# Rebalancing the motif-term products between the vector and GpSimd engines in the nine-shift pipeline

A Trainium2 kernel in raw Bass, reviewed for correctness before it was run.

## The reference

~~~python
import numpy as np
import jax
import jax.numpy as jnp
def _softmax(x, axis=-1):
    return jax.nn.softmax(x, axis=axis)
def _gelu(x):
    return jax.nn.gelu(x, approximate=True)
def _silu(x):
    return jax.nn.silu(x)
def _sigmoid(x):
    return jax.nn.sigmoid(x)
def _layernorm(x, axis=-1, eps=1e-05):
    m = jnp.mean(x, axis=axis, keepdims=True)
    v = jnp.var(x, axis=axis, keepdims=True)
    return (x - m) / jnp.sqrt(v + eps)
def _scatter_add(tgt, idx, src, axis=0):
    return tgt.at[idx].add(src)
def _segment_sum(src, seg, n):
    return jax.ops.segment_sum(src, seg, n)
kernel_name = 'mk_conv_preact_d2_conv_nhwc192_r2_d35baf'
def setup_inputs(seed: int=0):
    np.random.seed(seed)
    _w = jnp.asarray
    def _rec_inputs():
        import jax
        import jax.numpy as jnp
        _gk = jax.random.key(seed)
        x = -0.0002221 + 1 * jax.random.normal(jax.random.fold_in(_gk, 1), (2, 128, 128, 96), jnp.float32)
        return x
    x = _rec_inputs()
    def _L0_conv_setup():
        import jax, jax.numpy as jnp
        import numpy as np
        DN = ('NHWC', 'HWIO', 'NHWC')
        def _mdta(x, w_qkv, b_qkv, w_dw, b_dw, temperature, w_out, b_out):
            B, H, W, C = x.shape
            heads = temperature.shape[1]
            c = C // heads
            qkv = jax.lax.conv_general_dilated(x, w_qkv, (1, 1), 'SAME', dimension_numbers=DN) + b_qkv
            qkv = jax.lax.conv_general_dilated(qkv, w_dw, (1, 1), 'SAME', dimension_numbers=DN, feature_group_count=3 * C) + b_dw
            q, k, v = jnp.split(qkv, 3, axis=-1)
            def to_heads(t):
                return t.reshape(B, H * W, heads, c).transpose(0, 2, 3, 1)
            q, k, v = (to_heads(q), to_heads(k), to_heads(v))
            q = q / jnp.maximum(jnp.linalg.norm(q, axis=-1, keepdims=True), 1e-12)
            k = k / jnp.maximum(jnp.linalg.norm(k, axis=-1, keepdims=True), 1e-12)
            attn = jnp.einsum('bhcn,bhdn->bhcd', q, k) * temperature
            attn = jax.nn.softmax(attn, axis=-1)
            out = jnp.einsum('bhcd,bhdn->bhcn', attn, v)
            out = out.transpose(0, 3, 1, 2).reshape(B, H, W, C)
            out = jax.lax.conv_general_dilated(out, w_out, (1, 1), 'SAME', dimension_numbers=DN) + b_out
            return out
        key = jax.random.key(seed)
        ks = jax.random.split(key, 5)
        B, H, W, C = (2, 128, 128, 96)
        heads = 4
        x = jax.random.normal(ks[0], (B, H, W, C), dtype=jnp.float32)
        w_qkv = jax.random.normal(ks[1], (1, 1, C, 3 * C), dtype=jnp.float32) * 0.05
        b_qkv = jnp.zeros((3 * C,), dtype=jnp.float32)
        w_dw = jax.random.normal(ks[2], (3, 3, 1, 3 * C), dtype=jnp.float32) * 0.05
        b_dw = jnp.zeros((3 * C,), dtype=jnp.float32)
        temperature = jnp.ones((1, heads, 1, 1), dtype=jnp.float32)
        w_out = jax.random.normal(ks[3], (1, 1, C, C), dtype=jnp.float32) * 0.05
        b_out = jnp.zeros((C,), dtype=jnp.float32)
        return {'x': x, 'w_qkv': w_qkv, 'b_qkv': b_qkv, 'w_dw': w_dw, 'b_dw': b_dw, 'temperature': temperature, 'w_out': w_out, 'b_out': b_out}
    _L0_conv_all = _L0_conv_setup()
    _L0_conv_in = {k: v for k, v in _L0_conv_all.items() if k in ('w_qkv', 'b_qkv', 'w_dw', 'b_dw', 'temperature', 'w_out', 'b_out')}
    del _L0_conv_all
    def _L1_conv_setup():
        import jax, jax.numpy as jnp
        import numpy as np
        G = 16
        K = 3
        key = jax.random.key(seed)
        feature = jax.random.normal(key, (2, 64, 96, 96), dtype=jnp.float32)
        return {'feature': feature}
    _L1_conv_all = _L1_conv_setup()
    _L1_conv_in = {k: v for k, v in _L1_conv_all.items() if k in ()}
    del _L1_conv_all
    return {'x': x, 'L0_conv_w_qkv': _L0_conv_in['w_qkv'], 'L0_conv_b_qkv': _L0_conv_in['b_qkv'], 'L0_conv_w_dw': _L0_conv_in['w_dw'], 'L0_conv_b_dw': _L0_conv_in['b_dw'], 'L0_conv_temperature': _L0_conv_in['temperature'], 'L0_conv_w_out': _L0_conv_in['w_out'], 'L0_conv_b_out': _L0_conv_in['b_out']}
def reference(x, L0_conv_w_qkv, L0_conv_b_qkv, L0_conv_w_dw, L0_conv_b_dw, L0_conv_temperature, L0_conv_w_out, L0_conv_b_out):
    import jax
    import jax.numpy as jnp
    def _L0_conv_ref(x, w_qkv, b_qkv, w_dw, b_dw, temperature, w_out, b_out):
        import jax, jax.numpy as jnp
        import numpy as np
        DN = ('NHWC', 'HWIO', 'NHWC')
        def _mdta(x, w_qkv, b_qkv, w_dw, b_dw, temperature, w_out, b_out):
            B, H, W, C = x.shape
            heads = temperature.shape[1]
            c = C // heads
            qkv = jax.lax.conv_general_dilated(x, w_qkv, (1, 1), 'SAME', dimension_numbers=DN) + b_qkv
            qkv = jax.lax.conv_general_dilated(qkv, w_dw, (1, 1), 'SAME', dimension_numbers=DN, feature_group_count=3 * C) + b_dw
            q, k, v = jnp.split(qkv, 3, axis=-1)
            def to_heads(t):
                return t.reshape(B, H * W, heads, c).transpose(0, 2, 3, 1)
            q, k, v = (to_heads(q), to_heads(k), to_heads(v))
            q = q / jnp.maximum(jnp.linalg.norm(q, axis=-1, keepdims=True), 1e-12)
            k = k / jnp.maximum(jnp.linalg.norm(k, axis=-1, keepdims=True), 1e-12)
            attn = jnp.einsum('bhcn,bhdn->bhcd', q, k) * temperature
            attn = jax.nn.softmax(attn, axis=-1)
            out = jnp.einsum('bhcd,bhdn->bhcn', attn, v)
            out = out.transpose(0, 3, 1, 2).reshape(B, H, W, C)
            out = jax.lax.conv_general_dilated(out, w_out, (1, 1), 'SAME', dimension_numbers=DN) + b_out
            return out
        return _mdta(x, w_qkv, b_qkv, w_dw, b_dw, temperature, w_out, b_out)
    def _L1_conv_ref(feature):
        import jax, jax.numpy as jnp
        import numpy as np
        G = 16
        K = 3
        B, C, H, W = feature.shape
        Cg = C // G
        Hm, Wm = (H - K + 1, W - K + 1)
        L = Hm * Wm
        slices = [feature[:, :, ki:ki + Hm, kj:kj + Wm] for ki in range(K) for kj in range(K)]
        patches = jnp.stack(slices, axis=2)
        motif = patches.reshape(B, G, Cg * 9, L).reshape(B, G, 9, Cg, L)
        gram = jnp.einsum('bgjcl,bgjdl->bgjcd', motif, motif)
        sq = jnp.einsum('bgjcl,bgjcl->bgjc', motif, motif)
        d2 = sq[..., :, None] + sq[..., None, :] - 2.0 * gram
        eye = jnp.eye(Cg, dtype=bool)
        d2 = jnp.where(eye, jnp.inf, d2)
        nn_idx = jnp.argmin(d2, axis=-1)
        u_max = jnp.max(nn_idx, axis=-1)
        c_max = jnp.sum(nn_idx == u_max[..., None], axis=-1).astype(feature.dtype)
        motif_nn = jnp.take_along_axis(motif, u_max[..., None, None], axis=3)
        term = jnp.floor(motif * motif_nn * c_max[..., None, None] / Cg)
        batch_mask = (jnp.arange(B) != 0).astype(feature.dtype).reshape(B, 1, 1, 1, 1)
        out_ser = motif * batch_mask + term
        ser2 = out_ser.reshape(B, G, 9 * Cg, L).reshape(B, G, Cg, 9, Hm, Wm)
        out = jnp.zeros((B, G, Cg, H, W), feature.dtype)
        for k in range(K * K):
            ki, kj = (k // K, k % K)
            out = out.at[:, :, :, ki:ki + Hm, kj:kj + Wm].add(ser2[:, :, :, k])
        return out.reshape(B, C, H, W)
    def _gn(v, G=32, eps=1e-05):
        B_, H_, W_, C_ = v.shape
        g = v.reshape(B_, H_, W_, G, C_ // G)
        m = jnp.mean(g, axis=(1, 2, 4), keepdims=True)
        s = jnp.var(g, axis=(1, 2, 4), keepdims=True)
        return ((g - m) / jnp.sqrt(s + eps)).reshape(v.shape)
    def _ln_c(v, eps=1e-06):
        m = jnp.mean(v, axis=-1, keepdims=True)
        s = jnp.var(v, axis=-1, keepdims=True)
        return (v - m) / jnp.sqrt(s + eps)
    def _ln_t(v, eps=1e-05):
        m = jnp.mean(v, axis=-1, keepdims=True)
        s = jnp.var(v, axis=-1, keepdims=True)
        return (v - m) / jnp.sqrt(s + eps)
    def _to_tokens(v):
        B_, H_, W_, C_ = v.shape
        return v.reshape(B_, H_ * W_, C_)
    def _from_tokens(t, like):
        return t.reshape(like.shape)
    x = x + _L0_conv_ref(_gn(x), L0_conv_w_qkv, L0_conv_b_qkv, L0_conv_w_dw, L0_conv_b_dw, L0_conv_temperature, L0_conv_w_out, L0_conv_b_out)
    x = x + _L1_conv_ref(_gn(x))
    return x
_drawn_inputs = setup_inputs
def setup_inputs(seed=0):
    import zlib
    import numpy as np
    out = dict(_drawn_inputs(seed))
    spreads = {'L0_conv_b_qkv': (0.0, 0.289),
     'L0_conv_b_dw': (0.0, 0.1),
     'L0_conv_temperature': (1.0, 0.6),
     'L0_conv_b_out': (0.0, 0.1)}
    factors = {}
    for name, (base, spread) in spreads.items():
        noise = np.random.default_rng([zlib.crc32(name.encode()), seed]).standard_normal(out[name].shape)
        drawn = base * np.exp(spread * noise) if base else spread * noise
        out[name] = jnp.asarray(drawn.astype(out[name].dtype))
    for name, factor in factors.items():
        out[name] = (out[name] * factor).astype(out[name].dtype)
    return out
~~~

## The kernel before

This version passed the check below.

Parts that the change does not touch are left out, as marked.

~~~python
from contextlib import ExitStack
import concourse.bass as bass
from concourse import mybir
ALU = mybir.AluOpType
ACT = mybir.ActivationFunctionType
X = mybir.AxisListType.X
F32 = mybir.dt.float32
F16 = mybir.dt.float16
BF16 = mybir.dt.bfloat16
I32 = mybir.dt.int32
U32 = mybir.dt.uint32
P = 128
B, H, W, C = 2, 128, 128, 96
HEADS = 4
HC = C // HEADS
CV = C + 1
GN = 32
GC = C // GN
TAPS = [(dy, dx) for dy in range(3) for dx in range(3)]
WSCALE = 1024.0
PLANE = W * C
MG = 16
MC = 8
KK = 9
MR = MC * KK
HM, WM = W - 2, C - 2
ROUND = 1.5 * 2.0 ** 23
BIG = 1.0e30
TWO_ONES = 0x3C003C00
PADW = W + 2
XCR = C + 6
QROWS = 32
NQ = H // QROWS
# ... lines 34 to 82 left out
STACKS = 13
# ... lines 84 to 99 left out
def prepare(nc, k, ins, x, img, img_in):
    with ExitStack() as ctx:
        sb = lambda n, s, d: ctx.enter_context(nc.sbuf_tensor(n, s, d))
        sem = lambda n: ctx.enter_context(nc.semaphore(n))
# ... lines 104 to 111 left out
        ps_wv = ctx.enter_context(nc.psum_tensor("ps_wv", [C, 2, 512], F32))
# ... lines 113 to 201 left out
ATT_SEMS = ("stat_ready", "stat_summed", "stat_rooted", "a_dve", "padded", "ones_made", "ones_in", "turned",
# ... lines 203 to 205 left out
def attention(nc, b, k, x, img, x1_dram, x1_out, sems):
    UNITS = H // 4
    PAIRS = H // 2
    MOVES = 6
    with ExitStack() as ctx:
        sb = lambda n, s, d: ctx.enter_context(nc.sbuf_tensor(f"{n}{b}", s, d))
        psum = lambda n, s: ctx.enter_context(nc.psum_tensor(f"{n}{b}", s, F32))
# ... lines 213 to 301 left out
        def _(dve):
# ... lines 303 to 383 left out
            PER = QROWS // 4
# ... lines 385 to 537 left out
def motif_grams(nc, b, k, img, f_dram, x1_out, pick_dram, att_sems):
    with ExitStack() as ctx:
        sb = lambda n, s, d: ctx.enter_context(nc.sbuf_tensor(f"{n}{b}", s, d))
        psum = lambda n, s: ctx.enter_context(nc.psum_tensor(f"{n}{b}", s, F32))
        sem = lambda n: ctx.enter_context(nc.semaphore(f"{n}{b}"))
# ... lines 543 to 569 left out
        PER = 6
        Q = 4
# ... lines 572 to 597 left out
            sp.wait_ge(x1_out, 16 * Q)
            sp.wait_ge(f_out, 16 * Q)
        @block.gpsimd
        def _(pool):
            for q in range(1, Q):
                r = slice(32 * q, 32 * q + 32)
                pool.wait_ge(sub_done, q + 1)
                if q == 1:
                    pool.wait_ge(f_done, 1)
                fg = f[:, r, :].rearrange("p y (g j) -> p y g j", j=GC)
                nc.gpsimd.tensor_tensor(fg, fg, mom[:, 1, :].unsqueeze(1).unsqueeze(3)
                                        .to_broadcast([P, 32, GN, GC]), ALU.mult).then_inc(f_done, 1)
        @block.scalar
        def _(act):
            group_stats_root(nc, act, k, ps_s, mom, summed, rooted)
            def high(i, s, first):
                act.wait_ge(stage_in[s], i * 48 + 48)
                if not first:
                    act.wait_ge(main_done, i * 2 + (s - 1))
                nc.scalar.activation(by_shift(patches[s], 0), stage[s][0:HM], ACT.Copy).then_inc(hi_done, 1)
            def halve(i, s, first):
                act.wait_ge(main_done, i * 2 + (s + 1))
                if not first:
                    act.wait_ge(a_done, i * 2 + (s - 1))
                nc.scalar.activation(half[:, s, :], ps_a[s][0:MR, 0:MR], ACT.Copy, scale=0.5).then_inc(half_done, 1)
            def store(q):
                act.wait_ge(f_done, q + 1)
                r = slice(32 * q, 32 * q + 32)
                act.dma_start(by_planes(f_dram)[:, r, :], f[:, r, :]).then_inc(f_out, 16)
            high(0, 0, True)
            high(0, 1, True)
            store(0)
            for s in range(2):
                halve(0, s, True)
                high(1, s, False)
                store(s + 1)
            store(3)
            with act.Fori(1, MG // 2 - 1) as i:
                for s in range(2):
                    halve(i, s, False)
                    high(i + 1, s, False)
            for s in range(2):
                halve(MG // 2 - 1, s, False)
            for step, dst in enumerate((g_turn, g_all)):
                for j in range(3):
                    n = min(PER, MG - PER * j)
                    act.wait_ge(post_pe, 3 * step + j + 1)
                    nc.scalar.activation(dst[:, PER * j:PER * j + n, :],
                                         ps_t[j][0:MR, 0:n * MR].rearrange("p (g r) -> p g r", r=MR),
                                         ACT.Copy).then_inc(post_act, 1)
        @block.tensor
        def _(pe):
            group_stats_sums(nc, pe, k, part, ps_s, ready, summed)
            def grams(i, s, first):
                pe.wait_ge(lo_done, i * 2 + (s + 1))
                if not first:
                    pe.wait_ge(a_done, i * 2 + (s - 1))
                for w in range(WM):
                    cols = slice(3 * MC * w, 3 * MC * w + MR)
                    last = nc.tensor.matmul(ps_a[s][0:MR, 0:2 * MR], patches[s][0:HM, 0, cols],
                                            patches[s][0:HM, :, cols], start=(w == 0), stop=(w == WM - 1))
                last.then_inc(main_done, 1)
            grams(0, 0, True)
            grams(0, 1, True)
            with pe.Fori(1, MG // 2) as i:
                grams(i, 0, False)
                grams(i, 1, False)
            pe.wait_ge(a_done, MG)
            for g in range(MG):
                last = nc.tensor.matmul(ps_t[g // PER][0:MR, (g % PER) * MR:(g % PER) * MR + MR], g_half[:, g, :],
                                        k["order"][:, :], start=True, stop=True)
                if g % PER == PER - 1 or g == MG - 1:
                    last.then_inc(post_pe, 1)
            for g in range(MG):
                if g % PER == 0:
                    pe.wait_ge(post_act, g // PER + 1)
                out = ps_t[g // PER][0:MR, (g % PER) * MR:(g % PER) * MR + MR]
                nc.tensor.matmul(out, g_turn[:, g, :], k["order"][:, :], start=True, stop=False)
                last = nc.tensor.matmul(out, k["order"][:, :], g_turn[:, g, :], start=False, stop=True)
                if g % PER == PER - 1 or g == MG - 1:
                    last.then_inc(post_pe, 1)
            pe.wait_ge(pick_pe, 1)
            nc.tensor.matmul(ps_a[0][0:MR, 0:MG * MC], k["same_block"][:, :],
                             tmp[:].rearrange("p g d -> p (g d)"), start=True, stop=True).then_inc(post_pe, 1)
            pe.wait_ge(pick_pe, 2)
            nc.tensor.transpose(ps_a[1][0:MG, 0:MR], mn[:, :], k["ident"][0:MR, 0:MR]).then_inc(post_pe, 1)
        @block.vector
        def _(dve):
            c = Count(dve, own)
            group_stats(nc, dve, c, k["stats"], k["dev"], part, ps_s, mom, ready, summed, rooted)
            moment = lambda m: mom[:, m, :].unsqueeze(1).unsqueeze(3).to_broadcast([P, 32, GN, GC])
            for q in range(Q):
                r = slice(32 * q, 32 * q + 32)
                fg = f[:, r, :].rearrange("p y (g j) -> p y g j", j=GC)
                nc.vector.tensor_tensor(fg, img[:, r, :].rearrange("p y (g j) -> p y g j", j=GC), moment(0),
                                        ALU.subtract).then_inc(sub_done, 1)
                if q == 0:
                    dve.wait_ge(sub_done, 1)
                    nc.vector.tensor_tensor(fg, fg, moment(1), ALU.mult).then_inc(f_done, 1)
            def low(i, s):
                dve.wait_ge(hi_done, i * 2 + (s + 1))
                nc.vector.tensor_tensor(by_shift(patches[s], 1), stage[s][0:HM], by_shift(patches[s], 0),
                                        ALU.subtract).then_inc(lo_done, 1)
            def half_gram(i, s):
                dve.wait_ge(half_done, i * 2 + (s + 1))
                nc.vector.tensor_tensor(g_half[:, bass.ds(i * 2 + s, 1), :],
                                        ps_a[s][0:MR, MR:2 * MR].unsqueeze(1), half[:, s, :].unsqueeze(1),
                                        ALU.add).then_inc(a_done, 1)
            low(0, 0)
            low(0, 1)
            with dve.Fori(0, MG // 2 - 1) as i:
                for s in range(2):
                    half_gram(i, s)
                    low(i + 1, s)
            for s in range(2):
                half_gram(MG // 2 - 1, s)
            dve.wait_ge(post_act, 6)
            c.then_wait(nc.vector.tensor_tensor(g_all[:], g_all[:], k["same_block"][:, :].unsqueeze(1)
                                                .to_broadcast([MR, MG, MR]), ALU.mult))
            c.then_wait(nc.vector.tensor_reduce(blk[:], g_all[:].rearrange("p g (j d) -> p g d j", d=MC), X,
                                                ALU.add))
            own8 = k["own"][:, :].unsqueeze(1).to_broadcast([MR, MG, MC])
            iota8 = k["iota"][0:MR, 0:MC].unsqueeze(1).to_broadcast([MR, MG, MC])
            c.then_wait(nc.vector.tensor_tensor(tmp[:], blk[:], own8, ALU.mult))
            c.then_wait(nc.vector.tensor_reduce(sqc[:, :], tmp[:], X, ALU.add))
            dve.sem_inc(pick_pe, 1)
            dve.wait_ge(post_pe, 7)
            c.then_wait(nc.vector.tensor_tensor(d2[:], ps_a[0][0:MR, 0:MG * MC].rearrange("p (g d) -> p g d", d=MC),
                                                sqc[:, :].unsqueeze(2).to_broadcast([MR, MG, MC]), ALU.add))
            c.then_wait(nc.vector.scalar_tensor_tensor(d2[:], blk[:], -2.0, d2[:], ALU.mult, ALU.add))
            c.then_wait(nc.vector.tensor_scalar(tmp[:], own8, BIG, None, ALU.mult))
            c.then_wait(nc.vector.tensor_tensor(d2[:], d2[:], tmp[:], ALU.add))
            c.then_wait(nc.vector.tensor_reduce(mn[:, :], d2[:], X, ALU.min))
            c.then_wait(nc.vector.tensor_tensor(d2[:], d2[:], mn[:, :].unsqueeze(2).to_broadcast([MR, MG, MC]),
                                                ALU.is_equal))
            c.then_wait(nc.vector.tensor_scalar(tmp[:], iota8, -float(MC), None, ALU.add))
            c.then_wait(nc.vector.tensor_tensor(tmp[:], tmp[:], d2[:], ALU.mult))
            c.then_wait(nc.vector.tensor_reduce(mn[:, :], tmp[:], X, ALU.min))
            c.then_wait(nc.vector.tensor_scalar(mn[:, :], mn[:, :], float(MC), None, ALU.add))
            dve.sem_inc(pick_pe, 1)
            dve.wait_ge(post_pe, 8)
            c.then_wait(nc.vector.tensor_copy(nnt[:, :], ps_a[1][0:MG, 0:MR]))
            u, ge, cu, ku, kui, t1, t2, cm = (sel[:, j, :] for j in range(8))
            jj = k["iota"][0:MG, 0:KK]
            c.then_wait(nc.vector.tensor_reduce(u, nnt[:, :].rearrange("p (j d) -> p j d", d=MC), X, ALU.max))
            c.then_wait(nc.vector.tensor_tensor(eq2[:, :].rearrange("p (j d) -> p j d", d=MC),
                                                nnt[:, :].rearrange("p (j d) -> p j d", d=MC),
                                                u.unsqueeze(2).to_broadcast([MG, KK, MC]), ALU.is_equal))
            c.then_wait(nc.vector.tensor_reduce(cm, eq2[:, :].rearrange("p (j d) -> p j d", d=MC), X, ALU.add))
            c.then_wait(nc.vector.tensor_tensor(t1, u, jj, ALU.subtract))
            c.then_wait(nc.vector.tensor_scalar(ge, t1, 0.0, None, ALU.is_ge))
            c.then_wait(nc.vector.tensor_scalar(t1, t1, float(KK), None, ALU.add))
            c.then_wait(nc.vector.scalar_tensor_tensor(ku, ge, -float(KK), t1, ALU.mult, ALU.add))
            c.then_wait(nc.vector.scalar_tensor_tensor(cu, ge, -1.0, jj, ALU.add, ALU.add))
            c.then_wait(nc.vector.tensor_scalar(t1, ku, 3.0, None, ALU.is_ge))
            c.then_wait(nc.vector.tensor_scalar(t2, ku, 6.0, None, ALU.is_ge))
            c.then_wait(nc.vector.tensor_tensor(kui, t1, t2, ALU.add))
            c.then_wait(nc.vector.scalar_tensor_tensor(t1, kui, float(C - 3), ku, ALU.mult, ALU.add))
            c.then_wait(nc.vector.scalar_tensor_tensor(t2, cu, float(PLANE), t1, ALU.mult, ALU.add))
            c.then_wait(nc.vector.tensor_scalar(offs[:, :], t2, k["group_base"][0:MG, :], None,
                                                ALU.add))
            dve.sem_inc(picks, 1)
            c.then_wait(nc.vector.tensor_scalar(cm, cm, 1.0 / MC, None, ALU.mult))
            dve.sem_inc(picks, 1)
def motif_terms(nc, b, k, x, f_dram, x1_dram, pick_dram, out):
    R = 16
    N = H // R
    SLOTS = 4
    NR = R + 2
    BR = 4
    PRODS, RNDS = 4, 3
    with ExitStack() as ctx:
        sb = lambda n, s, d: ctx.enter_context(nc.sbuf_tensor(f"{n}{b}", s, d))
        sem = lambda n: ctx.enter_context(nc.semaphore(f"{n}{b}"))
        near = sb("near", [P, SLOTS, NR * C], F32)
        near2 = sb("near2", [P, SLOTS, NR * C], F32)
        fc = sb("fc", [P, SLOTS, R * C], F32)
        x1c = sb("x1c", [P, SLOTS, R * C], F32)
        prod = sb("prod", [P, PRODS, R, WM], F32)
        rnd_m = sb("rnd_m", [P, 2, R, WM], F32)
        rnd = sb("rnd", [P, RNDS, R, WM], F32)
        over = sb("over", [P, 2, R, WM], BF16)
        if b + 1 < B:
            x_next = sb("x_next", [P, 2 * QROWS, C], F32)
            next_in = [sem(f"next_in{j}_") for j in range(2)]
            next_stats = sem("next_stats")
        pick = sb("pick", [P, 4], F32)
        scale = sb("scale", [P, KK], F32)
        index_f = sb("index_f", [P, 2, N], F32)
        index = sb("index", [P, 2, N], I32)
        acc = [ctx.enter_context(nc.psum_tensor(f"acc{s}_{b}", [P, R // BR, 512], F32)) for s in range(2)]
        (pick_in, own, scaled, indexed, edged, prod_v, prod_p, rm_done, rnd_done, over_done, acc_done, out_ready,
         fold) = (
            sem(n) for n in ("pick_in", "t_dve", "scaled", "indexed", "edged", "prod_v", "prod_p", "rm_done",
                             "rnd_done", "over_done", "acc_done", "out_ready", "fold"))
        stored, near_in, near2_in, fc_in, x1_in = ([sem(f"{n}{j}_") for j in range(SLOTS)]
                                                   for n in ("stored", "near_in", "near2_in", "fc_in", "x1_in"))
        moved = [sem(f"moved{s}_") for s in range(2)]
        steps = [(2 * m + s, sh) for m in range(N // 2) for sh in range(KK) for s in range(2)]
        number = {st: n for n, st in enumerate(steps)}
        on_pool = [sh in (1, 3, 5, 7) for i, sh in steps]
        STATS_PER, STATS_AT, LOAD_AT = 13, 19, 6
        after = {i: number[(i, KK - 1)] + 1 for i in range(N)}
        first_row = lambda i: max(R * i - 2, 0)
        last_row = lambda i: min(R * i + R - 1, HM - 1)
        def product_made(eng, n):
            eng.wait_ge(prod_p if on_pool[n] else prod_v, sum(p == on_pool[n] for p in on_pool[:n + 1]))
        def product_inputs(eng, n):
            i, sh = steps[n]
            s = i % SLOTS
            if sh == 0:
                eng.wait_ge(near_in[s], 16 * (i // SLOTS + 1))
                eng.wait_ge(fc_in[s], 16 * (i // SLOTS + 1))
                eng.wait_ge(edged, 2 if i == N - 1 else 1)
            else:
                eng.wait_ge(moved[i % 2], 16 * (8 * (i // 2) + sh))
            if n >= PRODS:
                eng.wait_ge(over_done, n - PRODS + 1)
        def product(vec, n):
            i, sh = steps[n]
            s, (dy, dx) = i % SLOTS, TAPS[sh]
            fv = fc[:, s, :].rearrange("p (r c) -> p r c", c=C)[:, :, dx:dx + WM]
            nv = near[:, s, :].rearrange("p (r c) -> p r c", c=C)[:, 2 - dy:2 - dy + R, 0:WM]
            return vec.tensor_tensor(prod[:, n % PRODS], fv, nv, ALU.mult)
        def run(i):
            a = (first_row(i) - (R * i - 2)) * C
            return slice(a, a + (last_row(i) - first_row(i)) * C + WM)
        out_p = out[b].rearrange("y x c -> y (x c)")
        block = ctx.enter_context(nc.Block())
        @block.sync
        def _(sp):
            def load_rows(dst, src, i, sem_):
                sp.dma_start(dst[:, i % SLOTS, :], src[:, R * i * C:(R * i + R) * C]).then_inc(sem_[i % SLOTS], 16)
            for j in range(2):
                for half_ in range(2):
                    sp.dma_start(pick[:, 2 * j + half_:2 * j + half_ + 1],
                                 pick_dram[b, j, half_].rearrange("g (c o) -> (g c) o", o=1)
                                 ).then_inc(pick_in, 16)
            def load_next(q, piece):
                rows, slot = QROWS // 4, QROWS * (q % 2)
                if q >= 2 and piece == 0:
                    sp.wait_ge(next_stats, q - 1)
                sp.dma_start(x_next[:, slot + rows * piece:slot + rows * (piece + 1), :],
                             x[b + 1].rearrange("y x c -> x y c")[:, QROWS * q + rows * piece:
                                                                  QROWS * q + rows * (piece + 1), :]
                             ).then_inc(next_in[q % 2], 16)
            def store(i):
                sp.wait_ge(out_ready, i + 1)
                sp.dma_start(out_p[:, R * i * C:(R * i + R) * C], x1c[:, i % SLOTS, :]
                             ).then_inc(stored[i % SLOTS], 16)
            for i in range(2):
                load_rows(fc, f_dram, i, fc_in)
            for n, (i, sh) in enumerate(steps):
                if sh >= 1:
                    if sh == 1:
                        sp.wait_ge(near2_in[i % SLOTS], 16 * (i // SLOTS + 1))
                    product_made(sp, n - 2)
                    sp.dma_start(near[MC - sh:P:MC, i % SLOTS, run(i)], near2[MC - sh:P:MC, i % SLOTS, run(i)]
                                 ).then_inc(moved[i % 2], 16)
                if sh == 3 and i + 2 < N:
                    if i >= 2:
                        product_made(sp, number[(i - 2, KK - 1)])
                        product_made(sp, number[(i - 2, KK - 2)])
                        if b == 1:
                            sp.wait_ge(fold, i - 1)
                    load_rows(fc, f_dram, i + 2, fc_in)
                if i >= 2 and sh == 1:
                    store(i - 2)
                if sh == 1 and i < 2:
                    load_rows(x1c, x1_dram, i, x1_in)
                q, part = (n - LOAD_AT) // STATS_PER, (n - LOAD_AT) % STATS_PER
                if b + 1 < B and 0 <= q < NQ and part in (0, 3, 6, 9):
                    load_next(q, part // 3)
                if sh == 5 and i + 2 < N:
                    if i >= 2:
                        sp.wait_ge(stored[(i + 2) % SLOTS], 16 * ((i + 2) // SLOTS))
                    load_rows(x1c, x1_dram, i + 2, x1_in)
            for i in range(N - 2, N):
                store(i)
            for j in range(SLOTS):
                sp.wait_ge(stored[j], 16 * (N // SLOTS))
        @block.gpsimd
        def _(pool):
            def gather(i, second):
                s = i % SLOTS
                pool.indirect_dma_start(
                    (near2 if second else near)[:, s, run(i)], None, f_dram.rearrange("y (e o) -> (y e) o", o=1),
                    bass.IndirectOffsetOnAxis(ap=index[:, second, i:i + 1], axis=0)
                ).then_inc((near2_in if second else near_in)[s], 16)
            nc.gpsimd.memset(near[:, 0, 0:2 * C], 0.0).then_inc(edged, 1)
            pool.wait_ge(indexed, 1)
            for second in range(2):
                gather(0, second)
                gather(1, second)
            for n, (i, sh) in enumerate(steps):
                if sh in (2, 4) and i + 2 < N:
                    if sh == 2 and i >= 2:
                        product_made(pool, number[(i - 2, KK - 1)])
                        product_made(pool, number[(i - 2, KK - 2)])
                    if sh == 2 and i + 2 == N - 1:
                        nc.gpsimd.memset(near[:, (i + 2) % SLOTS, R * C:NR * C], 0.0).then_inc(edged, 1)
                    gather(i + 2, sh // 2 - 1)
                if on_pool[n]:
                    product_inputs(pool, n)
                    product(nc.gpsimd, n).then_inc(prod_p, 1)
        @block.vector
        def _(dve):
            c = Count(dve, own)
            dve.wait_ge(pick_in, 64)
            for i in range(N):
                last = nc.vector.tensor_scalar(index_f[:, :, i], pick[:, 0:2], float(first_row(i) * C), None,
                                               ALU.add)
            c.then_wait(last)
            nc.vector.tensor_copy(index[:], index_f[:]).then_inc(indexed, 1)
            nc.vector.tensor_scalar(scale[:, :], k["second_block"][:, :], pick[:, 3:4], None, ALU.mult)
            c.then_wait(nc.vector.tensor_scalar(k["first_part"][:, :], k["second_block"][:, :], -1.0, 1.0, ALU.mult,
                                                ALU.add))
            nc.vector.scalar_tensor_tensor(scale[:, :], k["first_part"][:, :], pick[:, 2:3], scale[:, :],
                                           ALU.mult, ALU.add).then_inc(scaled, 1)
            dve.wait_ge(scaled, 1)
            def overshoot(n):
                sh = steps[n][1]
                dve.wait_ge(rnd_done, n + 1)
                if n >= 2:
                    dve.wait_ge(acc_done, n - 1)
                nc.vector.scalar_tensor_tensor(over[:, n % 2], prod[:, n % PRODS], scale[:, sh:sh + 1],
                                               rnd[:, n % RNDS], ALU.mult, ALU.is_lt).then_inc(over_done, 1)
            def finish(i):
                dve.wait_ge(acc_done, after[i])
                dve.wait_ge(x1_in[i % SLOTS], 16 * (i // SLOTS + 1))
                if b == 1:
                    dve.wait_ge(fold, i + 1)
                v = x1c[:, i % SLOTS, :].rearrange("p (m c) -> p m c", c=BR * C)
                nc.vector.tensor_tensor(v, v, acc[i % 2][:, :, 0:BR * C], ALU.add).then_inc(out_ready, 1)
            def own_patches(i):
                s = i % SLOTS
                dve.wait_ge(fc_in[s], 16 * (i // SLOTS + 1))
                dve.wait_ge(x1_in[s], 16 * (i // SLOTS + 1))
                fv = fc[:, s, :].rearrange("p (r c) -> p r c", c=C)
                xv = x1c[:, s, :].rearrange("p (r c) -> p r c", c=C)
                top, end = (2 if i == 0 else 0), (R - 2 if i == N - 1 else R)
                rows = [(slice(top, end), 3.0)]
                rows += [(slice(r, r + 1), r + 1.0) for r in range(top)]
                rows += [(slice(r, r + 1), float(R - r)) for r in range(end, R)]
                for r, in_rows in rows:
                    for cols, in_cols in ((slice(2, C - 2), 3.0), (slice(0, C, C - 1), 1.0),
                                          (slice(1, C - 1, C - 3), 2.0)):
                        last = nc.vector.scalar_tensor_tensor(xv[:, r, cols], fv[:, r, cols], in_rows * in_cols,
                                                              xv[:, r, cols], ALU.mult, ALU.add)
                last.then_inc(fold, 1)
            def stats_share(n):
                q, part = (n - STATS_AT) // STATS_PER, (n - STATS_AT) % STATS_PER
                if 0 <= q < NQ:
                    if part == 0:
                        dve.wait_ge(next_in[q % 2], 64 * (q // 2 + 1))
                    groups = range(GN * part // STATS_PER, GN * (part + 1) // STATS_PER)
                    last = chunk_stats(nc, x_next, QROWS * (q % 2), k["stats"], q, groups)
                    if part == STATS_PER - 1:
                        last.then_inc(next_stats, 1)
            LAG = 2
            for n in range(len(steps) + LAG):
                if n < len(steps) and not on_pool[n]:
                    product_inputs(dve, n)
                    product(nc.vector, n).then_inc(prod_v, 1)
                if n >= LAG:
                    overshoot(n - LAG)
                    i, sh = steps[n - LAG]
                    if i >= 2 and sh == 0:
                        finish(i - 2)
                    if b == 1 and sh == 3:
                        own_patches(i)
                if b + 1 < B and n < len(steps):
                    stats_share(n)
            finish(N - 2)
            finish(N - 1)
            if b + 1 < B:
                dve.wait_ge(next_stats, NQ)
        @block.scalar
        def _(act):
            act.wait_ge(scaled, 1)
            for n, (i, sh) in enumerate(steps):
                product_made(act, n)
                if n >= 2:
                    act.wait_ge(rnd_done, n - 1)
                nc.scalar.activation(rnd_m[:, n % 2], prod[:, n % PRODS], ACT.Identity,
                                     bias=k["plus_round"][:, 0:1], scale=scale[:, sh:sh + 1]).then_inc(rm_done, 1)
                act.wait_ge(rm_done, n + 1)
                if n >= RNDS:
                    act.wait_ge(acc_done, n - RNDS + 1)
                nc.scalar.activation(rnd[:, n % RNDS], rnd_m[:, n % 2], ACT.Identity,
                                     bias=k["minus_round"][:, 0:1]).then_inc(rnd_done, 1)
        @block.tensor
        def _(pe):
            for n, (i, sh) in enumerate(steps):
                dx = TAPS[sh][1]
                bank = acc[i % 2]
                if sh == 0:
                    if i >= 2:
                        pe.wait_ge(out_ready, i - 1)
                    for m in range(R // BR):
                        nc.tensor.matmul(bank[:, m, 0:BR * C], k["zeros"][:, 0:P], k["zeros"][:, 0:BR * C],
# ... lines 999 to 1009 left out
def build(nc, x, w_qkv, b_qkv, w_dw, b_dw, temperature, w_out, b_out, out):
    f_dram = [nc.dram_tensor(f"f_planes{b}", (H, PLANE), F32).ap() for b in range(B)]
    x1_dram = [nc.dram_tensor(f"x1_planes{b}", (H, PLANE), F32).ap() for b in range(B)]
    pick_dram = nc.dram_tensor("picks_dram", (B, 2, 2, MG, MC), F32).ap()
    ins = dict(w_qkv=w_qkv, b_qkv=b_qkv, w_dw=w_dw, b_dw=b_dw, temperature=temperature, w_out=w_out, b_out=b_out)
    with ExitStack() as ctx:
        sb = lambda n, s, d: ctx.enter_context(nc.sbuf_tensor(n, s, d))
# ... lines 1017 to 1030 left out
        x1_out = [ctx.enter_context(nc.semaphore(f"x1_out{b}")) for b in range(B)]
        att_sems = {n: ctx.enter_context(nc.semaphore(n)) for n in ATT_SEMS}
        for b in range(B):
            with nc.sbuf_tensor(f"img{b}", [P, H, C], F32) as img:
# ... lines 1035 to 1039 left out
_INS = ["x", "L0_conv_w_qkv", "L0_conv_b_qkv", "L0_conv_w_dw", "L0_conv_b_dw", "L0_conv_temperature",
        "L0_conv_w_out", "L0_conv_b_out"]
def kernel(**inputs):
# ... lines 1043 to 1048 left out
    for name in _INS:
        a = np.ascontiguousarray(inputs[name])
        arrays[f"in_{name}"] = a
        args.append(nc.dram_tensor(f"in_{name}", a.shape, my.dt.from_np(a.dtype), kind="ExternalInput").ap())
    out = nc.dram_tensor("out_0", (B, H, W, C), F32, kind="ExternalOutput").ap()
# ... lines 1054 to 1057 left out
~~~

## The change

The motif-term stage multiplies a feature tile by nine shifted neighbour patches, and `on_pool` decides which engine makes each product. The change gives the ninth shift to GpSimd as well, so GpSimd makes shifts 1, 3, 5, 7 and 8 and the vector engine keeps 0, 2, 4 and 6. The vector engine also carries the overshoot comparison, the output sums and the next image's statistics, so one product fewer per tile should shorten its span. All waits on products go through `product_made`, which derives its engine and count from `on_pool`.

~~~diff
--- before.py
+++ after.py
@@ -794,9 +794,9 @@
                                                    for n in ("stored", "near_in", "near2_in", "fc_in", "x1_in"))
         moved = [sem(f"moved{s}_") for s in range(2)]
         steps = [(2 * m + s, sh) for m in range(N // 2) for sh in range(KK) for s in range(2)]
         number = {st: n for n, st in enumerate(steps)}
-        on_pool = [sh in (1, 3, 5, 7) for i, sh in steps]
+        on_pool = [sh in (1, 3, 5, 7, 8) for i, sh in steps]
         STATS_PER, STATS_AT, LOAD_AT = 13, 19, 6
         after = {i: number[(i, KK - 1)] + 1 for i in range(N)}
         first_row = lambda i: max(R * i - 2, 0)
         last_row = lambda i: min(R * i + R - 1, HM - 1)
~~~

## The check

The check is the build for the chip, then a run in the instruction-level simulator with its race detector on. The run must end, and the outputs must be finite and agree with the reference within bounds. The ways it can end:

A. it passes
B. a data race: two accesses to the same memory (SBUF, PSUM or DRAM) that nothing orders, a PSUM bank conflict among them
C. a semaphore race: a wait that different increments can meet, or an increment or clear that is not ordered with a wait and can change what the wait sees
D. deadlock or hang: instructions wait on each other for ever, whether the build finds the cycle, the simulator stops, or the run times out
E. NaN or inf turns up in an output or on the way
F. wrong values: finite, but they differ from the reference by more than the check allows
G. a read of memory that was never written or still holds another tile's data, or an access out of bounds
H. the build refuses the kernel: no space, an operand or instruction that the hardware rules do not allow, or a check of the builder such as low-precision accumulation
I. the chip stops the program with an error

## The review, before the run

**Counts.** There are 72 steps, 18 per pair of tiles. Per pair, `prod_v` now rises by 8 and `prod_p` by 10. `product_made` recounts both from `on_pool`, so ACT and SP wait for the right values.

**prod ring.** Product n waits `over_done >= n - 3`. Overshoot n-4 follows ACT's read of that slot through `rnd_done`. This is safe on either engine.

**fc reload.** SP waits for products (i-2,8) and (i-2,7), both now on GpSimd. The last vector reader is (i-2,6). SP itself waited for that one before issuing the shift-7 move, so the reload is safe.

**near and near2 gathers.** GpSimd waits on its own `prod_p` for (i-2,8). Its product (i-2,7) waited on `moved`, whose move followed vector product (i-2,6). The last move out of `near2` was awaited by GpSimd's own product (i-2,8). Both are safe.

**Deadlock.** GpSimd's step 16 needs `over_done >= 13`, that is overshoot 12, which the vector engine issues at loop 14. Its self-waits refer to the previous pair of tiles. No cycle was found.

**Shapes and numerics.** The operands and the fp32 multiply are unchanged, all in SBUF, which GpSimd may access. Nothing new is uninitialised.

**moved semaphores (least trust).** `moved[i % 2]` is shared by all moves of one parity. Each reader waits for an exact prefix: `16 * (8 * (i // 2) + sh)`. That is sound only if one move per parity is outstanding. The Trainium skill's page on DMA bandwidth and descriptors warns that when two DMAs in flight share a semaphore, the later one's partial increments can fill the count for the earlier one.

Within a tile the rule holds. SP waits `product_made(sp, n - 2)`, and that product waited for the previous move. At shift 1 the awaited product is shift 0, which waits on `near_in`, `fc_in` and `edged`, but not on `moved`. The chain across tiles must therefore come from somewhere else.

Before the change it came from vector program order. Product (0,8), step 16, waited `moved[0] >= 128` on the vector engine. Product (2,0), step 18, followed on the same engine. SP's wait for product 18 (`prod_v >= 11`) therefore implied that move 16 had landed and its wait had passed.

After the change, product 16 is on GpSimd (the ninth `prod_p`). SP at step 20, move (2,1), waits only `near2_in[2]` and `prod_v >= 9` (product 18). Product 18 needs `over_done >= 15`, overshoot 14, which is (0,7). Earlier vector work reaches only overshoot 15. Overshoot 16 comes after product 18 in vector loop 18.

The gathers for tile 2 were issued at steps 4 and 8, and its fc load at step 6. `store(0)` comes after move 20 in SP's code. None of these implies product 16.

So move 20 may increment `moved[0]` while GpSimd still waits there for 128 and move 16 is in flight. Increments from either DMA can meet the wait. The same gap recurs at (2,8)→(4,1) and (4,8)→(6,1).

Odd tiles stay ordered. `store(2m)` precedes move (2m+3,1), and `finish(2m)` comes after the overshoot of (2m+1,8).

Typical timing probably hides this. Products 15, 16 and 18 take microseconds, so move 16 will normally have landed and the values will look right. A detector that follows ordering instead of observed timing should still report the semaphore. The data hazard behind it is GpSimd reading `near` slot 0 before move 16 lands, but the first broken rule is the shared count.

Chances: A 19%, B 6%, C 70%, D 2%, E 0%, F 2%, G 0%, H 1%, I 0%.
Forecast: C

## The result

The version failed with a semaphore race.

~~~text
SemaphoreRace: SP (I-8437) increments semaphore 199:moved0_0 from 128 to 144 and is not ordered after Pool (I-8641)'s wait for it >= 128, which can be met by SP (I-8431) (incremented it to 128) and also by this update: on hardware the wait may pass after either.
~~~

## The repair

A later version passed the same check. Against the failing version:

~~~diff
--- before.py
+++ after.py
@@ -789,19 +789,19 @@
         (pick_in, own, scaled, indexed, edged, prod_v, prod_p, rm_done, rnd_done, over_done, acc_done, out_ready,
          fold) = (
             sem(n) for n in ("pick_in", "t_dve", "scaled", "indexed", "edged", "prod_v", "prod_p", "rm_done",
                              "rnd_done", "over_done", "acc_done", "out_ready", "fold"))
         stored, near_in, near2_in, fc_in, x1_in = ([sem(f"{n}{j}_") for j in range(SLOTS)]
                                                    for n in ("stored", "near_in", "near2_in", "fc_in", "x1_in"))
         moved = [sem(f"moved{s}_") for s in range(2)]
         steps = [(2 * m + s, sh) for m in range(N // 2) for sh in range(KK) for s in range(2)]
         number = {st: n for n, st in enumerate(steps)}
-        on_pool = [sh in (1, 3, 5, 7, 8) for i, sh in steps]
+        on_pool = [i % 2 == 1 for i, sh in steps]
         STATS_PER, STATS_AT, LOAD_AT = 13, 19, 6
         after = {i: number[(i, KK - 1)] + 1 for i in range(N)}
         first_row = lambda i: max(R * i - 2, 0)
         last_row = lambda i: min(R * i + R - 1, HM - 1)
         def product_made(eng, n):
             eng.wait_ge(prod_p if on_pool[n] else prod_v, sum(p == on_pool[n] for p in on_pool[:n + 1]))
         def product_inputs(eng, n):
             i, sh = steps[n]
             s = i % SLOTS
@@ -848,33 +848,33 @@
             for i in range(2):
                 load_rows(fc, f_dram, i, fc_in)
             for n, (i, sh) in enumerate(steps):
                 if sh >= 1:
                     if sh == 1:
                         sp.wait_ge(near2_in[i % SLOTS], 16 * (i // SLOTS + 1))
                     product_made(sp, n - 2)
                     sp.dma_start(near[MC - sh:P:MC, i % SLOTS, run(i)], near2[MC - sh:P:MC, i % SLOTS, run(i)]
                                  ).then_inc(moved[i % 2], 16)
-                if sh == 3 and i + 2 < N:
+                if sh == 5 and i + 2 < N:
                     if i >= 2:
                         product_made(sp, number[(i - 2, KK - 1)])
                         product_made(sp, number[(i - 2, KK - 2)])
                         if b == 1:
                             sp.wait_ge(fold, i - 1)
                     load_rows(fc, f_dram, i + 2, fc_in)
-                if i >= 2 and sh == 1:
+                if i >= 2 and sh == 2:
                     store(i - 2)
                 if sh == 1 and i < 2:
                     load_rows(x1c, x1_dram, i, x1_in)
                 q, part = (n - LOAD_AT) // STATS_PER, (n - LOAD_AT) % STATS_PER
                 if b + 1 < B and 0 <= q < NQ and part in (0, 3, 6, 9):
                     load_next(q, part // 3)
-                if sh == 5 and i + 2 < N:
+                if sh == 4 and i + 2 < N:
                     if i >= 2:
                         sp.wait_ge(stored[(i + 2) % SLOTS], 16 * ((i + 2) // SLOTS))
                     load_rows(x1c, x1_dram, i + 2, x1_in)
             for i in range(N - 2, N):
                 store(i)
             for j in range(SLOTS):
                 sp.wait_ge(stored[j], 16 * (N // SLOTS))
         @block.gpsimd
         def _(pool):
@@ -884,25 +884,25 @@
                     (near2 if second else near)[:, s, run(i)], None, f_dram.rearrange("y (e o) -> (y e) o", o=1),
                     bass.IndirectOffsetOnAxis(ap=index[:, second, i:i + 1], axis=0)
                 ).then_inc((near2_in if second else near_in)[s], 16)
             nc.gpsimd.memset(near[:, 0, 0:2 * C], 0.0).then_inc(edged, 1)
             pool.wait_ge(indexed, 1)
             for second in range(2):
                 gather(0, second)
                 gather(1, second)
             for n, (i, sh) in enumerate(steps):
-                if sh in (2, 4) and i + 2 < N:
-                    if sh == 2 and i >= 2:
+                if sh in (1, 3) and i + 2 < N:
+                    if sh == 1 and i >= 2:
                         product_made(pool, number[(i - 2, KK - 1)])
                         product_made(pool, number[(i - 2, KK - 2)])
-                    if sh == 2 and i + 2 == N - 1:
+                    if sh == 1 and i + 2 == N - 1:
                         nc.gpsimd.memset(near[:, (i + 2) % SLOTS, R * C:NR * C], 0.0).then_inc(edged, 1)
-                    gather(i + 2, sh // 2 - 1)
+                    gather(i + 2, sh // 2)
                 if on_pool[n]:
                     product_inputs(pool, n)
                     product(nc.gpsimd, n).then_inc(prod_p, 1)
         @block.vector
         def _(dve):
             c = Count(dve, own)
             dve.wait_ge(pick_in, 64)
             for i in range(N):
                 last = nc.vector.tensor_scalar(index_f[:, :, i], pick[:, 0:2], float(first_row(i) * C), None,
~~~

## Which parts matter

Each of these was run through the same check:

- only the part of the repair at lines 798 to 798 (from `on_pool = [sh in (1, 3, 5, 7, 8) for i, sh in steps]`) of the failing version: passed the check
- only the part of the repair at lines 857 to 857 (from `if sh == 3 and i + 2 < N:`) of the failing version: failed with a semaphore race, as before
- only the part of the repair at lines 864 to 864 (from `if i >= 2 and sh == 1:`) of the failing version: failed with a semaphore race, as before
- only the part of the repair at lines 871 to 871 (from `if sh == 5 and i + 2 < N:`) of the failing version: failed with a semaphore race, as before
- only the part of the repair at lines 893 to 899 (from `if sh in (2, 4) and i + 2 < N:`) of the failing version: failed with a semaphore race, as before

## Why

The only changed line is `on_pool = [sh in (1, 3, 5, 7, 8) for i, sh in steps]`. It puts the ninth product of every tile on GpSimd and leaves the first product of the next same-parity tile on the vector engine.

**The count.** `moved[0]` rises by 16 for each move of an even tile. Tile 0 makes eight moves, at shifts 1 to 8, so the shift-8 move (step 16) takes it to 128. The shift-1 move of tile 2 (step 20) takes it from 128 to 144. Product (0,8) waits for `16 * (8 * (i // 2) + sh)`, which is 128. These are the three numbers in the message: a Pool wait for 128, an SP increment to 128, and an SP increment from 128 to 144 that is not ordered after that wait.

**The missing order.** At step 20, SP waits for `near2_in[2]` and then for `product_made(sp, n - 2)`, which is product 18, (2,0). That is a vector product, `prod_v >= 9`. At sh == 0, `product_inputs` waits on `near_in`, `fc_in` and `edged`, and then on `over_done >= 15`. The last of these reaches only overshoot 14, which is (0,7). In vector order, overshoot 16 follows product 18. `store(0)` would imply more, but SP issues it after the move. So nothing tells SP that Pool has passed its wait for 128 before SP starts the DMA that adds again.

In the earlier version shifts 0 and 8 both ran on the vector engine. Product 16 waited for 128 there before product 18 was issued, so SP's wait for product 18 carried the order.

Odd tiles keep an order by reading. `store(0)` stands before move (3,1) in SP's code. It needs `finish(0)`, which follows the overshoot of (1,8) in vector order.

**The repair.** The new line is `on_pool = [i % 2 == 1 for i, sh in steps]`. All products of even tiles run on the vector engine and all products of odd tiles on GpSimd. The last product of a tile and the first product of the next tile on the same `moved` semaphore then share one engine. Each time, SP's existing wait for the first product implies that the wait for the preceding multiple of 128 has passed.

That is a real order, so it cures the fault rather than silencing the check. Line 798 alone passed.

The other four parts move the `fc` load, the store, the `x1c` load and the gathers to other shifts. Each of them alone still failed with the same race, so none of them is the cure.

A smaller change that keeps GpSimd's five shifts would add `product_made(sp, number[(i - 2, KK - 1)])` before the move when `sh == 1 and i >= 2` (not run). Of SP's DMAs, product (i-2,8) needs only ones that SP has already issued by then, so by reading this adds no cycle.

The evidence does not settle whether the same gap between tiles 2 and 4 and between tiles 4 and 6 would also be reported, since the tool names one place. By reading, the same lines leave it open there.

## On a chip

It could do harm: the Trainium skill's page "DMA: Bandwidth & Descriptors" says that when two DMAs in flight share a semaphore, the later one's early engine increments can fill the count awaited for the earlier one. Pool could then multiply from `near` slot 0 before the shift-8 move has fully landed and give wrong values. By the code this needs that move to be still in flight when product 18 is done, so the window looks narrow; no run shown measured it.

## The review in hindsight

The review was right, and its numbers match the message: a Pool wait for 128 on `moved[0]`, met by move 16, with move 20 adding next. The deciding step was "The chain across tiles must therefore come from somewhere else." The review had seen that a shift-0 product does not wait on `moved`. It then looked for what had ordered the two moves before the change and found vector program order from product 16 to product 18.

It closed the other routes with numbers: `over_done >= 15` reaches only overshoot 14, and `store(0)` comes after the move. It also chose the semaphore race over wrong values, because values would normally look right while an ordering detector would object.

The fc reload holds too. The review does not mention `own_patches`, which reads `fc` on the vector engine for the second image, but that read comes before product (i-2,6) in vector order, so "The last vector reader is (i-2,6)" is right. `sp.wait_ge(fold, i - 1)` covers it as well.

## What to carry to other kernels

When work moves from one engine to another, list the orders that the old engine's program order gave for free, above all between the last step of one loop trip and the first step of the next. For a semaphore shared by successive DMAs with exact counts, check that the issuer of each DMA knows that the previous total has landed or that the wait for it has passed. Recomputed counts do not supply that order: here every `product_made` count was right and the race was still there.
